# A change to a kernel

A Trainium2 kernel in raw Bass. Each change is traced through the code before it is run; then its result is given, and at the end why.

## The inputs

From the reference program:

~~~python
kernel_name = 'mk_adaln_d2_jaxref_r8_0a8568'
~~~

The reference program's inputs, by name, type and shape:

~~~text
L0_attn_x: float32 [8, 512, 128]
L0_attn_ddlerp_w: float32 [128, 128]
L0_attn_mix_r: float32 [128]
L0_attn_mix_k: float32 [128]
L0_attn_mix_v: float32 [128]
L0_attn_mix_g: float32 [128]
L0_attn_mix_w: float32 [128]
L0_attn_r_w: float32 [128, 128]
L0_attn_k_w: float32 [128, 128]
L0_attn_v_w: float32 [128, 128]
L0_attn_g_w: float32 [128, 128]
L0_attn_w_w: float32 [128, 128]
L0_attn_out_w: float32 [128, 128]
L0_attn_gn_weight: float32 [128]
L0_attn_gn_bias: float32 [128]
L0_ffn_ln_scale: float32 [128]
L0_ffn_ln_bias: float32 [128]
L0_ffn_gate_w: float32 [8, 128]
L0_ffn_Wg: float32 [8, 128, 256]
L0_ffn_Wu: float32 [8, 128, 256]
L0_ffn_Wd: float32 [8, 256, 128]
L0_ffn_sWg: float32 [128, 256]
L0_ffn_sWu: float32 [128, 256]
L0_ffn_sWd: float32 [256, 128]
L0_c: float32 [8, 128]
L0_wmod: float32 [128, 768]
L1_attn_pos_emb: float32 [1024, 128]
L1_attn_global_memory: float32 [1, 64, 128]
L1_attn_conv_w: float32 [128, 128, 4]
L1_attn_conv_b: float32 [128]
L1_attn_gate_w: float32 [256, 128]
L1_attn_gate_b: float32 [128]
L1_attn_out_w: float32 [128, 128]
L1_attn_out_b: float32 [128]
L1_ffn_Wgate: float32 [128, 8]
L1_ffn_bgate: float32 [8]
L1_ffn_W1: float32 [8, 128, 256]
L1_ffn_b1: float32 [8, 256]
L1_ffn_W2: float32 [8, 128, 256]
L1_ffn_b2: float32 [8, 256]
L1_ffn_Wg: float32 [8, 256, 256]
L1_ffn_bg: float32 [8, 256]
L1_ffn_Wl: float32 [8, 256, 256]
L1_ffn_bl: float32 [8, 256]
L1_ffn_W3: float32 [8, 256, 128]
L1_ffn_b3: float32 [8, 128]
L1_c: float32 [8, 128]
L1_wmod: float32 [128, 768]
~~~

## The kernel

This version passes the check below. Parts that the changes do not touch are left out, as marked.

~~~python
from contextlib import ExitStack
import concourse.bass as bass
from concourse import mybir
F32 = mybir.dt.float32
I32 = mybir.dt.int32
U32 = mybir.dt.uint32
ALU = mybir.AluOpType
ACT = mybir.ActivationFunctionType
AX = mybir.AxisListType.X
P = 128
NB, T = 8, 512
NT = T // P
H, DH = 16, 8
E, F = 8, 256
FC = F // P
WIN = 64
G = 64
HG = 4
NHG = H // HG
QD = HG * DH
CAP = NB * T + P
MAXB = 2 * NB * T // P + E
YPAD = 2 * NB * T
ROW = P + 2
# ... lines 25 to 32 left out
C_ID, C_CEN, C_AVG, C_ONE, C_TRI, C_HEAD, C_IOTA = 0, P, 2 * P, 3 * P, 4 * P, 5 * P, 5 * P + H
# ... lines 34 to 36 left out
NC = C_BLK + MAXB
W_DD, W_R, W_K, W_V, W_G, W_W, W_O = range(7)
M_GA, M_SB, M_CB, M_GB = range(4)
def build(nc, io):
    nc.disable_value_cache = True
    with ExitStack() as ctx:
        def sb(name, shape, dt=F32):
            return ctx.enter_context(nc.sbuf_tensor(name, shape, dt))
        def sem(name):
            return ctx.enter_context(nc.semaphore(name))
        psum = ctx.enter_context(nc.psum_tensor("bank", [P, 8, 512], F32))
        bank = [psum[:, i, :] for i in range(8)]
        consts = sb("consts", [P, NC])
        ident, center, avg = consts[:, C_ID:C_ID + P], consts[:, C_CEN:C_CEN + P], consts[:, C_AVG:C_AVG + P]
# ... lines 51 to 80 left out
        gtT = sb("gtT", [P, 2 * G])
        x = sb("x", [P, NT, P])
        X = x[:, :, :]
# ... lines 84 to 95 left out
        expT_l = [e.rearrange("p g n -> p (g n)").rearrange("p (t h k q) -> p t h k q", t=2, k=2, q=WIN) for e in expT]
        w0d_rows = w0d[:, :, :, :].rearrange("p a c n -> p (a c n)").rearrange("p (a n) -> p a n", n=T)
        lgT = [rows[:, 3:5, :], w0d_rows[:, 0:2, :]]
        oT = w0d_rows[:, 2, :]
        xhf = w0d_rows[:, 3, :].rearrange("p (t d) -> p t d", t=NT)
        h2T1 = rows[:, 8, :]
        xTs = [hT[:, 1:T + 1], wsh[:, :]]
# ... lines 103 to 106 left out
        gmk = [rows[:, 9 + i, :].rearrange("p (r k) -> p r k", r=HG) for i in range(2)]
        negmax = rows[:, 11, :]
        maxg = rows[:, 5, :].rearrange("p (t c) -> p t c", t=NT)
# ... lines 110 to 113 left out
        mods = region[0:NB, 8:12, :].rearrange("b (l x) n -> b l x n", l=2)[:, :, 0, :].rearrange("b l (k d) -> b l k d", k=4)
# ... lines 115 to 141 left out
        srt, ex = sb("srt", [P, NT, E]), sb("ex", [P, NT, E])
# ... lines 143 to 159 left out
        nrm = hh[:, 1, :].rearrange("p (l w t h c) -> p l w t h c", l=2, w=2, t=2, c=DH)
        maxl = sb("maxl", [P, NT, P])
        values_g = sb("values_g", [P, NHG, HG * (QD + DH)])
        ones_g = sb("ones_g", [P, HG * (QD + DH)])
        values_l = sb("values_l", [P, NT, H // 2, 2 * DH + 1])
        mask4, mask32 = sb("mask4", [P, HG]), sb("mask32", [P, QD])
        negmask, anymask = sb("negmask", [P, HG]), sb("anymask", [P, 1])
        pick_g, pick_l = sb("pick_g", [P, HG, P]), sb("pick_l", [P, WIN])
# ... lines 168 to 182 left out
        class Semaphores(dict):
            def __missing__(self, name):
                assert name in names, name
                self[name] = sem(name)
# ... lines 187 to 193 stand in the diff
            shape = list(ap.shape)
            shape[axis] = n
            return ap.to_broadcast(shape)
        loads = [(consts[:, :], io["consts"]), (vecs[:, :], io["vecs"]), (cT[:, :, :], io["cT"]),
# ... lines 198 to 207 left out
        xsrc, xres = rows_of(io["x"]), rows_of(io["xres"])
# ... lines 209 to 212 left out
        xout = io["out"].rearrange("b (t p) d -> b p t d", p=P)
        SCAT = 2 * NT * 16
        TAB_STEPS, Q_STEPS, MOD_STEPS = 17, 12, 6
# ... lines 216 to 222 stand in the diff
            return b * PV_STEPS + HG * (r // 2 + 1) if r < HG else b * PV_STEPS + 2 * HG + 2
# ... lines 224 to 235 stand in the diff
                body(i * 2 + (l * PASSES + 1), i, 1, False)
            body((l + 1) * PASSES - 1, PASSES // 2, 0, True)
        def experts_from(engine, l, g, h, halves):
            n = (g - l * PASSES) * 2 * HB + h * HB
            ap = tab[0:1, 1, n:n + halves * HB] if isinstance(n, int) else tab[0:1, 1, bass.ds(n, halves * HB)]
            ex = nc.values_load_multi_w_load_instructions(ap, engines=[engine], min_val=0, max_val=E - 1,
# ... lines 242 to 258 left out
        def settled(eng):
            eng.sem_inc(S["settled"], 1)
# ... lines 261 to 266 left out
        def _(sp):
# ... lines 268 to 308 left out
            def one(ap, b):
                return ap[b:b + 1] if isinstance(b, int) else ap[bass.ds(b, 1)]
            def load_a(b):
                sp.dma_start(xa, one(xsrc, b).squeeze(0)).then_inc(S["load_a"], 16)
            def front(b, p):
                pass
            def step(i, p, units, prev, nxt, prev2):
# ... lines 316 to 341 left out
            def load_front(b):
                sp.dma_start(xf, one(xres, b).squeeze(0)).then_inc(S["load_f"], 16)
                sp.dma_start(yin, one(yres, b).squeeze(0)).then_inc(S["load_f"], 16)
                sp.dma_start(mgb, one(io["mods"][0, :, M_GB * P:(M_GB + 1) * P], b).squeeze(0).partition_broadcast(P)).then_inc(S["load_f"], 16)
            def store_front(b):
                sp.wait_ge(S["c_x0"], b * 3 + 3)
                settled(sp)
# ... lines 349 to 374 stand in the diff
                       (gball, io["mods"][1, :, M_GB * P:(M_GB + 1) * P].partition_broadcast(P))]
                      + [(xall[:, b, :, :], xres[b]) for b in range(NB)])
# ... lines 377 to 383 left out
        Xf = X.rearrange("p t d -> p (t d)")
        @block.vector
        def _(v):
# ... lines 387 to 395 left out
            def router(layer, b, eps, half):
# ... lines 397 to 422 left out
                V.tensor_tensor(ex[:, :, :], srt[:, :, :], bc(srt[:, :, 0], E, 2), ALU.subtract).then_inc(S["r_sorted"], 1)
# ... lines 424 to 437 left out
            def place(layer, b):
                s = S["q_f"]
                n = [0]
                def link(ins):
# ... lines 442 to 449 stand in the diff
                for t in range(NT):
                    link(V.tensor_tensor(base[:, t + 1, :], base[:, t, :], totals[:, t, :], ALU.add))
                link(V.tensor_tensor(pos[:, :, :], ranks, base[:, 0:NT, :], ALU.add))
# ... lines 453 to 462 left out
            def tables(layer):
# ... lines 464 to 470 left out
                nbf, cum, one = tnb[:, 0, :], tnb[:, 1, :], tnb[:, 2, :]
# ... lines 472 to 490 left out
            def experts(l):
                def m(x):
                    return S["m_" + x]
                def first(h):
# ... lines 495 to 516 left out
                def last(h):
# ... lines 518 to 620 left out
            def gate(b, p):
                v.wait_ge(S["a_tg"], b + 1)
                V.scalar_tensor_tensor(out=gss[p], in0=tg, scalar=1.0, in1=bank[2][:, :], op0=ALU.add,
                                       op1=ALU.mult).then_inc(S["a_gs"], 1)
# ... lines 625 to 679 left out
            def front(b, p):
                stats_first(b)
                shift(b)
                lerp(b)
                lerp_rv(b, p)
                gate(b, p)
            def step(i, p, units, prev, nxt, prev2):
# ... lines 687 to 732 left out
            def add_front(b, p):
                v.wait_ge(S["load_f"], 48 * b + 48)
                add_experts(b, "c_x0", xf, mgb)
            def stats_front(b, p):
                ln_stats(xf, "ln1_st", b + NB, statsf, mvf)
            def positions(b, p):
                v.wait_ge(S["c_hT"], b + 1)
                V.tensor_tensor(xTs[p], xTs[p], posT[:, :], ALU.add).then_inc(S["c_xT"], 1)
            def global_keys(b, p):
                v.wait_ge(S["c_comp"], b + 1)
# ... lines 743 to 756 stand in the diff
                    v.wait_ge(S[f"c_pv{r % 2}"], pv_count(b, r))
                V.reciprocal(recg, bank[7]).then_inc(S["c_rec"], 1)
                v.wait_ge(S["c_rec"], b * REC_STEPS + 1)
# ... lines 760 to 766 stand in the diff
                v.wait_ge(S["c_rec"], b * REC_STEPS + l + 2)
                for a in range(2):
                    half = slice(a * WIN, (a + 1) * WIN)
                    V.tensor_tensor(nrm[half, l, :, :, :, :].rearrange("p w t h c -> p w (t h) c"), pv[half, :, :, a * DH:(a + 1) * DH],
                                    bc(recl[half, :, :], DH, 3), ALU.mult).then_inc(S["c_nl"], 1)
            def mix(b, p):
                v.wait_ge(S["c_tm"], b + 1)
# ... lines 774 to 777 left out
                V.scalar_tensor_tensor(out=oT, in0=eT, scalar=0.5, in1=lgT[p][:, 0, :], op0=ALU.mult,
                                       op1=ALU.add).then_inc(S["c_oT"], 1)
# ... lines 780 to 786 stand in the diff
                v.wait_ge(S["c_xh2"], 4 * b + 4)
                v.wait_ge(S["pay_free"], NB + b + 1)
# ... lines 789 to 835 stand in the diff
            V.memset(ones_g[:, :].rearrange("p (r x) -> p r x", x=QD + DH)[:, :, 0:DH], 1.0).then_inc(S["prep_v"], 1)
            v.wait_ge(S["prep_v"], MASKS - 5)
            V.tensor_copy(pick_g[:, :, :], bc(mask32[:, 0:HG], P, 2)).then_inc(S["prep_v"], 1)
            V.tensor_scalar(negmask[:, :], mask32[:, 0:HG], -1.0, None, ALU.mult).then_inc(S["prep_v"], 1)
            V.tensor_reduce(anymask[:, :], mask32[:, 0:HG], axis=AX, op=ALU.max).then_inc(S["prep_v"], 1)
# ... lines 841 to 847 stand in the diff
            for b in range(NB):
                v.wait_ge(S[f"load_y{b // 2}"], 32)
                add_experts(b, "f_x", xall[:, b, :, :], gball[:, b, :], yall[:, b, :, :, :])
        @block.gpsimd
        def _(p):
# ... lines 853 to 866 left out
            def scatter(l, b, k):
                if k == 0:
                    p.wait_ge(S["a_h2" if l == 0 else "c_h2"], 2 * b + 2)
                    p.wait_ge(S["q_f"], (b + l * NB) * Q_STEPS + Q_STEPS)
                else:
                    p.wait_ge(S["copied"], b + l * NB + 1)
                settled(p)
                for t in range(NT):
                    p.indirect_dma_start(io["slots"], bass.IndirectOffsetOnAxis(ap=slot[:, k, t:t + 1], axis=0),
                                         pay[:, k, t, :], None).then_inc(S["scattered"], 16)
            def scattered(l, b):
                p.wait_ge(S["scattered"], (b + l * NB) * SCAT + SCAT)
                p.sem_inc(S["pay_free"], 1)
# ... lines 880 to 903 left out
            def front(b, p_):
                norm_first(b)
                decay(b, p_)
            def step(i, p_, units, prev, nxt, prev2):
# ... lines 908 to 934 left out
            def norm_front(b, q):
                ln_scale("ln1_st", "ln1_rs", b + NB, vepsf, mvf, rstdf)
                normalise("c_xh1", b, xhf, xf, mvf, rstdf)
            def local_keys(b, q):
                p.wait_ge(S["c_xT"], b + 1)
                G_.tensor_tensor(xmk[q][:, 0, :], xTs[q], mask4[:, 0:1].to_broadcast([P, T]), ALU.mult).then_inc(S["c_xm"], 1)
                for r in range(1, HG):
                    G_.tensor_scalar(xmk[q][:, r, :], xTs[q], mask4[:, r:r + 1], None, ALU.mult).then_inc(S["c_xm"], 1)
            def gated_out(b):
                p.wait_ge(S["load_k"], 32 * b + 32)
                G_.tensor_tensor(owg[:, :], wo1[:, :], mrow[:, M_GA, :], ALU.mult).then_inc(S["c_owg"], 1)
                G_.tensor_tensor(obg[:, :], outb[:, :], mrow[0:1, M_GA, :], ALU.mult).then_inc(S["c_owg"], 1)
            def difference(b, q):
# ... lines 948 to 970 stand in the diff
        @block.scalar
        def _(a):
            A = nc.scalar
            a.wait_ge(S["load_w"], 16 * len(loads))
            for l in range(2):
                A.activation(siluc[:, l, :], cT[:, l, :], ACT.Silu).then_inc(S["silu_c"], 1)
# ... lines 977 to 980 left out
            def col(l, k, b):
                return modT[:, l, k, b:b + 1] if isinstance(b, int) else modT[:, l, k, bass.ds(b, 1)]
# ... lines 983 to 1011 left out
            def front(b, p):
                modulate_first(b)
                decide(b)
                key(b, p)
                decay(b, p)
                gate_tanh(b)
            def step(i, p, units, prev, nxt, prev2):
# ... lines 1019 to 1051 left out
            def experts(l):
# ... lines 1053 to 1062 left out
                def gate(h, k):
                    if l == 0:
                        a.wait_ge(m("up"), num(h, k) + 1)
                        A.activation(bG[:, k, :], bank[k][:, 0:F], ACT.Silu).then_inc(m("g"), 1)
                    else:
                        a.wait_ge(m("s2"), num(h, k) - L1 + 1)
                        A.activation(bG[:, k, :], bS[:, k, 0:F], ACT.Silu).then_inc(m("g"), 1)
                def weigh(h, k):
# ... lines 1071 to 1074 left out
                    src = bank[7][:, k * P:(k + 1) * P] if l == 0 else bYb[:, k, :]
# ... lines 1076 to 1139 left out
                    z_T((0, 1))
                passes(a, l, body)
# ... lines 1142 to 1148 stand in the diff
            def local_values(b):
                a.wait_ge(S["c_va_t"], 2 * b + 1)
                for k in range(2):
                    A.activation(values_l[:, :, :, k * DH:(k + 1) * DH],
                                 bank[6].rearrange("p (t k h c) -> p k t h c", t=NT, k=2, c=DH)[:, k, :, :, :], ACT.Copy).then_inc(S["c_va"], 1)
# ... lines 1154 to 1160 stand in the diff
            def less_max_local(b):
                a.wait_ge(S["c_max_t"], 2 * b + 2)
                for r in range(HG):
                    A.activation(negmax_l[:, r, :], bank[4], ACT.Copy, scale=negmask[:, r:r + 1]).then_inc(S["c_neg"], 1)
            def exps(b, k, first):
                a.wait_ge(S["c_E"], b * E_STEPS + (NHG * (k + 1) if k < HG else NHG * HG + 2 * NHG * (k - HG + 1)))
                if k >= 2:
                    a.wait_ge(S[f"c_pv{k % 2}"], pv_count(b, k - 2))
                elif not first:
                    a.wait_ge(S[f"c_pv{k}"], pv_count(b - 1, HG + k))
                for g in range(NHG):
                    if k < HG:
                        A.activation(expT[k % 2][:, g, :], bank[g], ACT.Exp, scale=SCALE).then_inc(S["c_exp"], 1)
                    else:
                        A.activation(expT_l[k % 2][:, :, g % 2 * HG:(g % 2 + 1) * HG, g // 2, :],
# ... lines 1176 to 1221 stand in the diff
        @block.tensor
        def _(t_):
            M = nc.tensor.matmul
            def tile(i):
                return slice(i * P, (i + 1) * P)
            def transposes(out_bank, src):
                for t in range(NT):
                    ins = nc.tensor.transpose(out_bank[:, tile(t)], src[:, t, :], ident)
                return ins
            def project(out, src, layer):
                for t in range(NT):
                    ins = M(out[:, tile(t)], src[:, tile(t)], owg[:, :], start=True, stop=layer == 0)
                    if layer == 1:
                        ins = M(out[:, tile(t)], ones1[:, :], obg[:, :], start=False, stop=True)
                return ins
            def logits(layer, h2T=h2T):
                for t in range(NT):
                    ins = M(bank[ROUTE_BANK[layer]][:, t * E:(t + 1) * E], h2T[:, tile(t)], gatec[:, layer, :], start=True, stop=True)
                return ins
# ... lines 1241 to 1248 stand in the diff
            M(bank[7][:, 0:E], avg, gatetmp[:, :], start=True, stop=True)
            M(bank[7][:, E:2 * E], lnb_bc, gate0[:, :], start=True, stop=True)
# ... lines 1251 to 1255 left out
            for l in range(2):
                M(bank[l][0:NB, 0:3 * P], siluc[:, l, :], wmod[:, l, 2 * P:5 * P], start=True, stop=True)
                M(bank[l][0:NB, 3 * P:4 * P], siluc[:, l, :], wmod[:, l, 5 * P:6 * P], start=True, stop=True).then_inc(S["mod_mm"], 1)
# ... lines 1259 to 1274 left out
            def gate(b):
                mixed(b, bank[2], W_G, 1, "a_g")
# ... lines 1277 to 1293 left out
            def front(b, p):
                first_T(b)
                decide(b)
                key(b)
                decay(b)
                gate(b)
# ... lines 1300 to 1302 left out
            def step(i, p, units, prev, nxt, prev2):
# ... lines 1304 to 1462 left out
                    z_turn((0, 1))
                passes(t_, l, body)
# ... lines 1465 to 1509 stand in the diff
            def max_T(b, src, out, count):
                t_.wait_ge(S["c_mx"], b * UNITS + count)
# ... lines 1512 to 1530 stand in the diff
                    for t in range(2):
                        for w in range(2):
                            toks = slice((2 * l + t) * P + w * WIN, (2 * l + t) * P + (w + 1) * WIN)
                            for g in range(NHG):
                                out = bank[g][w * WIN:(w + 1) * WIN, t * 2 * P:(t + 1) * 2 * P]
                                if bias:
                                    ins = M(out, pick_l[heads(g), :], negmax_l[heads(g), :, toks], start=False, stop=True, skip_group_check=True)
# ... lines 1538 to 1543 stand in the diff
                    t_.wait_ge(S["c_exp"], b * UNITS + r * NHG + g + 1)
                    M(bank[6][heads(g), :], values_g[:, g, r * QD:(r + 1) * QD], expT[r % 2][:, g, :], start=r == 0, stop=r == HG - 1)
# ... lines 1546 to 1654 stand in the diff
def kernel(**inputs):
    import numpy as np
# ... lines 1657 to 1660 left out
    ins = {}
# ... lines 1662 to 1702 left out
    io = {n: nc.dram_tensor("in_" + n, a.shape, F32, kind="ExternalInput").ap() for n, a in ins.items()}
    io["out"] = nc.dram_tensor("out_x", (NB, T, P), F32, kind="ExternalOutput").ap()
    io["xres"] = nc.dram_tensor("xres", (NB, T, P), F32, kind="Internal").ap()
    io["mods"] = nc.dram_tensor("mods", (2, NB, 4 * P), F32, kind="Internal").ap()
    io["slots"] = nc.dram_tensor("slots", (E * CAP + E * P, ROW), F32, kind="Internal").ap()
    io["y"] = nc.dram_tensor("y", (YPAD + 2 * E * P, P), F32, kind="Internal").ap()
# ... lines 1709 to 1711 left out
~~~

## The check

Each version is built for the chip and then run in the instruction-level simulator with its race detector on. The run must end, and the outputs must be finite and agree with the reference within bounds. A version can fail by a data race, a semaphore race, a deadlock, NaN or inf, wrong values, a read of memory that it has not written, or a refusal by the build. The simulator fills memory that was never written with NaN and refuses most reads of bytes that still belong to an earlier tile.

## Change 1, to the kernel above

~~~diff
--- before.py
+++ after.py
@@ -187,7 +187,7 @@
                 return self[name]
         S = Semaphores()
         R_STEPS = (19, 18)
-        ROUTE_BANK = (6, 1)
+        ROUTE_BANK, RANK_BANK = (6, 6), (6, 7)
         block = ctx.enter_context(nc.Block())
         def bc(ap, n, axis):
             ap = ap.unsqueeze(axis)
@@ -216,7 +216,9 @@
         SCALE = float(DH) ** -0.5
         SG, SL = NT * NHG, 2 * NHG
         UNITS = SG + SL
-        RING = (2, 3, 4, 5, 0, 1)
+        BANK_G = (4, 5, 4, 5, 4, 5, 4, 5, 5, 4, 5, 4, 4, 5, 4, 5)
+        BANK_L = (4, 5, 4, 5, 4, 5, 5, 4)
+        VALUES_BANK = (6, 0)
         S_STEPS, E_STEPS, PV_STEPS, REC_STEPS, NEG_STEPS, VA_STEPS = 16, 32, 10, 3, 5, 3
         MASKS = 38
         def pv_count(b, r):
@@ -224,12 +226,9 @@
         def heads(g):
             return slice(g * QD, (g + 1) * QD)
         def attention_rows(eng, front, step):
-            front(0, 0)
-            step(0, 0, True, False, True)
-            for b in range(1, NB - 1):
-                step(b, b % 2, True, True, True)
-            step(NB - 1, 1, True, True, False)
-            step(NB, 0, False, True, False)
+            front()
+            for i in range(NB + 2):
+                step(i, i % 2, i < NB, 1 <= i <= NB, i + 1 < NB, i >= 2)
         def passes(eng, l, body):
             with eng.Fori(0, PASSES // 2) as i:
                 body(i * 2 + l * PASSES, i, 0, False)
@@ -349,26 +348,23 @@
                 sp.dma_start(one(xres, b).squeeze(0), xf).then_inc(S["st_xf"], 16)
                 sp.wait_ge(S["st_xf"], b * 16 + 16)
                 settled(sp)
-            def front(b, p):
-                load_front(b)
-                store_front(b)
-            def step(i, p, units, prev, nxt):
+            def front():
+                load_front(0)
+                store_front(0)
+            def step(i, p, units, prev, nxt, prev2):
                 if nxt:
                     sp.wait_ge(S["c_xh1"], i * NT + NT)
-                    settled(sp)
                     load_front(i + 1)
                 if prev:
-                    sp.dma_start(X, one(xres, i - 1).squeeze(0)).then_inc(S["load_k"], 16)
+                    sp.dma_start(X, xres[i - 1]).then_inc(S["load_k"], 16)
                     sp.dma_start(mrow[:, :, :].rearrange("p k d -> p (k d)"),
-                                 one(io["mods"][1, :, :], i - 1).squeeze(0).partition_broadcast(P)).then_inc(S["load_k"], 16)
+                                 io["mods"][1, i - 1, :].partition_broadcast(P)).then_inc(S["load_k"], 16)
                 if nxt:
                     store_front(i + 1)
                 if prev:
                     sp.wait_ge(S["c_h2"], (i - 1) * 2 + 2)
-                    settled(sp)
-                    sp.dma_start(one(xres, i - 1).squeeze(0), X).then_inc(S["st_x1"], 16)
+                    sp.dma_start(xres[i - 1], X).then_inc(S["st_x1"], 16)
                     sp.wait_ge(S["st_x1"], (i - 1) * 16 + 16)
-                    settled(sp)
             attention_rows(sp, front, step)
             sp.wait_ge(S["q_f"], 2 * NB * Q_STEPS)
             blocks(1, "load_bias", [(bgl[:, :, :], io["bgl"].partition_broadcast(P)), (b3, io["b3"].partition_broadcast(P)),
@@ -442,8 +438,8 @@
                     n[0] += 1
                     ins.then_inc(s, 1)
                     v.wait_ge(s, (b + layer * NB) * Q_STEPS + n[0])
-                ranks = bank[ROUTE_BANK[layer]][:, 64:64 + NT * E].rearrange("p (t e) -> p t e", e=E)
-                totals = bank[ROUTE_BANK[layer]][:, 128:128 + NT * E].rearrange("p (t e) -> p t e", e=E)
+                ranks = bank[RANK_BANK[layer]][:, 64:64 + NT * E].rearrange("p (t e) -> p t e", e=E)
+                totals = bank[RANK_BANK[layer]][:, 128:128 + NT * E].rearrange("p (t e) -> p t e", e=E)
                 link(V.tensor_copy(pay[:, :, :, P + 1].bitcast(U32), dcur[:, :, :]))
                 link(V.tensor_scalar(dcur[:, :, :], dcur[:, :, :], 2.0 * T, None, ALU.add))
                 v.wait_ge(S["q_p"], b + layer * NB + 1)
@@ -743,14 +739,14 @@
                 V.tensor_tensor(gmk[p], bc(gtT[:, :], HG, 1), bc(mask4[:, :], 2 * G, 2), ALU.mult).then_inc(S["c_gm"], 1)
             def max_global(b, n):
                 t, g = n // NHG, n % NHG
-                v.wait_ge(S[f"c_S{t % 2}"], b * S_STEPS + NHG * (t // 2 + 1))
-                V.tensor_reduce(maxg[:, t, g * QD:g * QD + HG], bank[RING[n % 6]].rearrange("p (h k) -> p h k", h=HG),
+                v.wait_ge(S[f"c_S{n % 2}"], b * S_STEPS + n // 2 + 1)
+                V.tensor_reduce(maxg[:, t, g * QD:g * QD + HG], bank[BANK_G[n]].rearrange("p (h k) -> p h k", h=HG),
                                 axis=AX, op=ALU.max).then_inc(S["c_mx"], 1)
             def max_local(b, m):
                 l, g = m // NHG, m % NHG
                 v.wait_ge(S[f"c_S{m % 2}"], b * S_STEPS + 2 * NHG + 2 * (m // 2 + 1))
                 V.tensor_reduce(maxl[:, 2 * l:2 * l + 2, g * QD:g * QD + HG],
-                                bank[4 + m % 2].rearrange("p (t h k) -> p t h k", t=2, h=HG),
+                                bank[BANK_L[m]].rearrange("p (t h k) -> p t h k", t=2, h=HG),
                                 axis=AX, op=ALU.max).then_inc(S["c_mx"], 1)
             def norm_global(b, p):
                 for r in (HG - 2, HG - 1):
@@ -760,7 +756,7 @@
                 V.tensor_tensor(lgT[p][:, 0, :], bank[6], recg, ALU.mult).then_inc(S["c_ng"], 1)
             def norm_local(b, l, first):
                 v.wait_ge(S[f"c_pv{l}"], pv_count(b, HG + l))
-                pv = psum[:, 4 + 2 * l:6 + 2 * l, 0:H * (2 * DH + 1)].rearrange("p w (h c) -> p w h c", c=2 * DH + 1)
+                pv = psum[:, VALUES_BANK[l]:VALUES_BANK[l] + 2, 0:H * (2 * DH + 1)].rearrange("p w (h c) -> p w h c", c=2 * DH + 1)
                 if l or not first:
                     v.wait_ge(S["c_ntr"], b * 2 + l)
                 V.reciprocal(recl[:, :, :], pv[:, :, :, 2 * DH]).then_inc(S["c_rec"], 1)
@@ -780,7 +776,7 @@
             def residual(b, p):
                 v.wait_ge(S["load_k"], 32 * b + 32)
                 v.wait_ge(S["c_proj"], b + 1)
-                V.tensor_tensor(Xf, Xf, bank[6], ALU.add).then_inc(S["c_x"], 1)
+                V.tensor_tensor(Xf, Xf, bank[5], ALU.add).then_inc(S["c_x"], 1)
                 v.wait_ge(S["c_x"], b + 1)
                 ln_stats(X, "ln2_st", b + NB)
             def modulate(b, p):
@@ -789,47 +785,59 @@
                 V.tensor_tensor(h2, xh[:, :, :], bc(mrow[:, M_CB, :], NT, 1), ALU.mult).then_inc(S["c_h2"], 1)
                 v.wait_ge(S["c_h2"], 2 * b + 1)
                 V.tensor_tensor(h2, h2, bc(mrow[:, M_SB, :], NT, 1), ALU.add).then_inc(S["c_h2"], 1)
-            def front(b, p):
-                add_front(b, p)
-                stats_front(b, p)
-                positions(b, p)
-                global_keys(b, p)
-            def step(i, p, units, prev, nxt):
+            def front():
+                add_front(0, 0)
+                stats_front(0, 0)
+                positions(0, 0)
+                global_keys(0, 0)
+            def step(i, p, units, prev, nxt, prev2):
                 b, q = i - 1, 1 - p
-                if prev:
-                    norm_local(b, 1, False)
-                if units:
-                    for n in range(SG):
-                        max_global(i, n)
+                if nxt:
+                    add_front(i + 1, q)
+                    stats_front(i + 1, q)
+                if units:
+                    max_local(i, 0)
+                    max_local(i, 1)
+                if prev2:
+                    router(1, i - 2, 0.0, 1)
+                    place(1, i - 2)
+                if units:
+                    max_local(i, 2)
+                    max_local(i, 3)
                 if prev:
                     mix(b, q)
                 if units:
-                    max_local(i, 0)
-                    max_local(i, 1)
+                    max_local(i, 4)
+                    max_local(i, 5)
+                if nxt:
+                    positions(i + 1, q)
+                if units:
+                    max_local(i, 6)
                 if prev:
                     residual(b, q)
                 if units:
-                    max_local(i, 2)
-                    max_local(i, 3)
-                if nxt:
-                    add_front(i + 1, q)
-                    stats_front(i + 1, q)
-                if units:
-                    for m in range(4, SL):
-                        max_local(i, m)
+                    max_local(i, 7)
+                if nxt:
+                    global_keys(i + 1, q)
+                if units:
+                    norm_global(i, p)
+                if nxt:
+                    for n in range(8):
+                        max_global(i + 1, n)
                 if prev:
                     modulate(b, q)
-                if units:
-                    norm_global(i, p)
-                if nxt:
-                    positions(i + 1, q)
-                    global_keys(i + 1, q)
+                if nxt:
+                    max_global(i + 1, 8)
+                    max_global(i + 1, 9)
                 if units:
                     norm_local(i, 0, not prev)
+                if nxt:
+                    for n in range(10, SG):
+                        max_global(i + 1, n)
+                if units:
+                    norm_local(i, 1, False)
                 if prev:
                     router(1, b, 0.0, 0)
-                    router(1, b, 0.0, 1)
-                    place(1, b)
             V.memset(maxg, 0.0).then_inc(S["prep_v"], 1)
             V.tensor_reduce(mask4[:, :], headmask.rearrange("p (g r) -> p r g", r=HG), axis=AX, op=ALU.max).then_inc(S["prep_v"], 1)
             V.tensor_reduce(mask32[:, :], ident.rearrange("p (g x) -> p x g", x=QD), axis=AX, op=ALU.max).then_inc(S["prep_v"], 1)
@@ -841,7 +849,10 @@
             v.wait_ge(S["prep_v"], MASKS - 1)
             V.tensor_copy(pick_l[:, :], anymask[:, 0:1].to_broadcast([P, WIN])).then_inc(S["prep_v"], 1)
             v.wait_ge(S["prep_v"], MASKS)
-            attention_rows(v, front, step)
+            front()
+            for n in range(SG):
+                max_global(0, n)
+            attention_rows(v, lambda: None, step)
             tables(1)
             experts(1)
             v.wait_ge(S["load_x"], 16 * (1 + NB))
@@ -948,23 +959,26 @@
                 p.wait_ge(S["c_nev"], b * 4 + 4)
                 p.wait_ge(S["c_ng"], b + 1)
                 G_.tensor_tensor(dT, lgT[q][:, 1, :], lgT[q][:, 0, :], ALU.subtract).then_inc(S["c_dl"], 1)
-            def front(b, q):
-                norm_front(b, q)
-                local_keys(b, q)
-            def step(i, q, units, prev, nxt):
+            def front():
+                norm_front(0, 0)
+                local_keys(0, 0)
+            def step(i, q, units, prev, nxt, prev2):
                 b, q_ = i - 1, 1 - q
+                if nxt:
+                    norm_front(i + 1, q_)
                 if prev:
                     gated_out(b)
                     difference(b, q_)
+                if prev2:
+                    scatter(1, i - 2, 0)
+                    scatter(1, i - 2, 1)
+                if prev:
                     ln_scale("ln2_st", "ln2_rs", b + NB)
                     normalise("c_xh2", b)
-                if nxt:
-                    norm_front(i + 1, q_)
+                if prev2:
+                    scattered(1, i - 2)
+                if nxt:
                     local_keys(i + 1, q_)
-                if prev:
-                    scatter(1, b, 0)
-                    scatter(1, b, 1)
-                    scattered(1, b)
             p.wait_ge(S["prep_v"], MASKS)
             attention_rows(p, front, step)
             results(1)
@@ -1142,7 +1156,7 @@
             experts(0)
             def modulate_front(b, p):
                 a.wait_ge(S["c_tr"], b + 1)
-                A.activation(xTs[p], bank[5], ACT.Identity, scale=col(1, 1, b), bias=col(1, 0, b)).then_inc(S["c_hT"], 1)
+                A.activation(xTs[p], bank[4], ACT.Identity, scale=col(1, 1, b), bias=col(1, 0, b)).then_inc(S["c_hT"], 1)
             def compressed(b):
                 a.wait_ge(S["c_conv"], b + 1)
                 A.activation(gtT[:, 0:G], bank[5][:, 0:G], ACT.Identity, bias=vec(V_CONVB)).then_inc(S["c_comp"], 1)
@@ -1154,7 +1168,7 @@
             def global_values(b):
                 a.wait_ge(S["c_va_t"], 2 * b + 2)
                 A.activation(values_g[:, :, :].rearrange("p g (r x) -> p g r x", x=QD + DH)[:, :, :, 0:DH],
-                             bank[7][:, 0:P].rearrange("p (g r c) -> p g r c", g=NHG, c=DH), ACT.Copy).then_inc(S["c_va"], 1)
+                             bank[4][:, 0:P].rearrange("p (g r c) -> p g r c", g=NHG, c=DH), ACT.Copy).then_inc(S["c_va"], 1)
             def less_max_global(b):
                 a.wait_ge(S["c_max_t"], 2 * b + 1)
                 A.activation(negmax, bank[7], ACT.Copy, scale=-1.0).then_inc(S["c_neg"], 1)
@@ -1176,46 +1190,50 @@
                                      bank[g].rearrange("p (t r q) -> p t r q", t=2, r=HG), ACT.Exp, scale=SCALE).then_inc(S["c_exp"], 1)
             def mixed_T(b, p, l):
                 a.wait_ge(S["c_ntr"], b * 2 + l + 1)
-                src = bank[0][0:WIN, :].rearrange("p (w t k q) -> p k w t q", w=2, t=2, k=2)
+                src = bank[5][0:WIN, :].rearrange("p (w t k q) -> p k w t q", w=2, t=2, k=2)
                 for k in range(2):
                     dst = lgT[p][k * WIN:(k + 1) * WIN, 1, :].rearrange("p (l t w q) -> p l w t q", l=2, t=2, w=2)
                     A.activation(dst[:, l, :, :, :], src[:, k, :, :, :], ACT.Copy).then_inc(S["c_nev"], 1)
             def gate_tanh(b):
                 a.wait_ge(S["c_gate"], b + 1)
                 A.activation(tT, bank[6], ACT.Tanh, scale=0.5, bias=gnv[:, 2:3]).then_inc(S["c_tm"], 1)
-            def front(b, p):
-                modulate_front(b, p)
-                compressed(b)
-            def step(i, p, units, prev, nxt):
+            def front():
+                modulate_front(0, 0)
+                compressed(0)
+            def step(i, p, units, prev, nxt, prev2):
                 b, q = i - 1, 1 - p
-                if prev:
-                    mixed_T(b, q, 0)
-                    mixed_T(b, q, 1)
-                if units:
+                if units:
+                    less_max_global(i)
                     local_values(i)
                     global_values(i)
                 if prev:
+                    mixed_T(b, q, 1)
+                if units:
+                    exps(i, 0, not prev)
+                if prev:
                     gate_tanh(b)
-                if units:
-                    less_max_global(i)
-                    for k in range(HG):
-                        exps(i, k, not prev)
+                if prev2:
+                    a.wait_ge(S["r_sorted"], i - 2 + NB + 1)
+                    A.activation(ex[:, :, :], ex[:, :, :], ACT.Exp).then_inc(S["r_exp"], 1)
+                if units:
+                    exps(i, 1, not prev)
+                    exps(i, 2, not prev)
+                if nxt:
+                    modulate_front(i + 1, q)
+                if units:
+                    exps(i, 3, not prev)
+                if nxt:
+                    compressed(i + 1)
+                if units:
                     less_max_local(i)
-                if nxt:
-                    modulate_front(i + 1, q)
-                if units:
                     exps(i, HG, not prev)
+                    exps(i, HG + 1, not prev)
                 if prev:
                     second_copy(1, b)
                     a.wait_ge(S["c_h2p"], b + 1)
                     A.activation(h2T1, bank[4], ACT.Copy).then_inc(S["c_h2T"], 1)
-                if nxt:
-                    compressed(i + 1)
-                if units:
-                    exps(i, HG + 1, not prev)
-                if prev:
-                    a.wait_ge(S["r_sorted"], b + NB + 1)
-                    A.activation(ex[:, :, :], ex[:, :, :], ACT.Exp).then_inc(S["r_exp"], 1)
+                if units:
+                    mixed_T(i, p, 0)
             a.wait_ge(S["prep_v"], MASKS)
             attention_rows(a, front, step)
             experts(1)
@@ -1241,8 +1259,8 @@
             def rank(l, b):
                 t_.wait_ge(S["q_m"], b + l * NB + 1)
                 ms = msum[:, :, :].rearrange("p t e -> p (t e)")
-                M(bank[ROUTE_BANK[l]][:, 64:64 + NT * E], consts[:, C_TRI:C_TRI + P], ms, start=True, stop=True)
-                M(bank[ROUTE_BANK[l]][:, 128:128 + NT * E], consts[:, C_ONE:C_ONE + P], ms, start=True, stop=True).then_inc(S["q_p"], 1)
+                M(bank[RANK_BANK[l]][:, 64:64 + NT * E], consts[:, C_TRI:C_TRI + P], ms, start=True, stop=True)
+                M(bank[RANK_BANK[l]][:, 128:128 + NT * E], consts[:, C_ONE:C_ONE + P], ms, start=True, stop=True).then_inc(S["q_p"], 1)
             t_.wait_ge(S["load_w"], 16 * len(loads))
             t_.wait_ge(S["prep_v"], 30)
             t_.wait_ge(S["silu_c"], 2)
@@ -1465,45 +1483,51 @@
             experts(0)
             def front_T(b):
                 t_.wait_ge(S["c_xh1"], 4 * b + 4)
-                transposes(bank[5], xhf).then_inc(S["c_tr"], 1)
+                transposes(bank[4], xhf).then_inc(S["c_tr"], 1)
             def compress(b, p):
                 t_.wait_ge(S["c_xT"], b + 1)
                 for k in range(4):
                     ins = M(bank[5][:, 0:G], convw[:, k, :], xTs[p][:, k:4 * G:4], start=k == 0, stop=k == 3)
                 ins.then_inc(S["c_conv"], 1)
-            def local_values(b, p, first):
-                if not first:
-                    t_.wait_ge(S["c_nl"], b * 4)
+            def local_values(b, p):
                 for t in range(NT):
                     ins = nc.tensor.transpose(bank[6][:, tile(t)], xTs[p][:, tile(t)], ident)
                 ins.then_inc(S["c_va_t"], 1)
             def global_values(b):
-                nc.tensor.transpose(bank[7][:, 0:P], gtT[:, :], ident).then_inc(S["c_va_t"], 1)
-            def score_global(b, p, n, first):
+                nc.tensor.transpose(bank[4][:, 0:P], gtT[:, :], ident).then_inc(S["c_va_t"], 1)
+            def score_global(b, p, n, prev):
                 t, g = n // NHG, n % NHG
                 if n == 0:
                     t_.wait_ge(S["c_gm"], b + 1)
-                if n >= 6:
-                    t_.wait_ge(S["c_mx"], b * UNITS + n - 5)
-                elif not first:
-                    if n < 2:
-                        t_.wait_ge(S["c_exp"], b * UNITS - 1 + n)
-                    elif n < 4:
-                        t_.wait_ge(S["c_nl"], b * 4 - 2)
-                    elif n == 4:
-                        t_.wait_ge(S["c_nev"], b * 4)
-                    else:
-                        t_.wait_ge(S["q_f"], (b + (NB - 1)) * Q_STEPS)
-                M(bank[RING[n % 6]], xTs[p][heads(g), tile(t)], gmk[p][heads(g), :, :], start=True, stop=True).then_inc(S[f"c_S{t % 2}"], 1)
-            def score_local(b, p, m):
+                    if b:
+                        t_.wait_ge(S["c_neg"], (b - 1) * NEG_STEPS + NEG_STEPS)
+                elif n == 1:
+                    t_.wait_ge(S["c_comp"], b + 1)
+                elif n == 9 and prev:
+                    t_.wait_ge(S["c_h2T"], b - 1)
+                elif n == 13 and b:
+                    t_.wait_ge(S["c_nev"], (b - 1) * 4 + 2)
+                else:
+                    last = max(w for w in range(n) if BANK_G[w] == BANK_G[n])
+                    t_.wait_ge(S["c_mx"], b * UNITS + last + 1)
+                M(bank[BANK_G[n]], xTs[p][heads(g), tile(t)], gmk[p][heads(g), :, :], start=True, stop=True).then_inc(S[f"c_S{n % 2}"], 1)
+            def score_local(b, p, m, nxt):
                 l, g = m // NHG, m % NHG
                 if m == 0:
                     t_.wait_ge(S["c_xm"], b * HG + HG)
-                t_.wait_ge(S["c_mx"], b * UNITS + SG - 1 + m)
+                    t_.wait_ge(S["c_va"], b * VA_STEPS + VA_STEPS)
+                elif m == 1:
+                    if b:
+                        t_.wait_ge(S["c_nev"], b * 4)
+                elif m == 7 and nxt:
+                    t_.wait_ge(S["c_hT"], b + 2)
+                else:
+                    last = max(w for w in range(m) if BANK_L[w] == BANK_L[m])
+                    t_.wait_ge(S["c_mx"], b * UNITS + SG + last + 1)
                 for t in range(2):
                     for w in range(2):
                         toks = slice((2 * l + t) * P + w * WIN, (2 * l + t) * P + (w + 1) * WIN)
-                        ins = M(bank[4 + m % 2][w * WIN:(w + 1) * WIN, t * 2 * P:(t + 1) * 2 * P], xTs[p][heads(g), toks],
+                        ins = M(bank[BANK_L[m]][w * WIN:(w + 1) * WIN, t * 2 * P:(t + 1) * 2 * P], xTs[p][heads(g), toks],
                                 xmk[p][heads(g), :, toks], start=True, stop=True)
                         if t:
                             ins.then_inc(S[f"c_S{m % 2}"], 1)
@@ -1512,19 +1536,19 @@
                 for t in range(NT):
                     ins = nc.tensor.transpose(out[:, tile(t)], src[:, t, :], ident)
                 ins.then_inc(S["c_max_t"], 1)
-            def again_global(b, p, r):
+            def again_global(b, p, r, bias):
                 for g in range(NHG):
-                    if r == 0:
-                        t_.wait_ge(S["c_mx"], b * UNITS + 11 + g)
-                    else:
+                    if bias:
+                        M(bank[g], pick_g[heads(g), r, :], negmax[heads(g), :], start=False, stop=True).then_inc(S["c_E"], 1)
+                        continue
+                    if r:
                         t_.wait_ge(S["c_exp"], b * UNITS + (r - 1) * NHG + g + 1)
+                    elif b and g < 2:
+                        t_.wait_ge(S["c_nl"], b * 4)
+                    elif b:
+                        t_.wait_ge(S["c_exp"], b * UNITS)
                     M(bank[g], gmk[p][heads(g), r, :], xTs[p][heads(g), :], start=True, stop=False)
-                if r == 0:
-                    t_.wait_ge(S["c_neg"], b * NEG_STEPS + 1)
-                for g in range(NHG):
-                    M(bank[g], pick_g[heads(g), r, :], negmax[heads(g), :], start=False, stop=True).then_inc(S["c_E"], 1)
             def again_local(b, p, l):
-                t_.wait_ge(S["c_exp"], b * UNITS + (HG + l) * NHG)
                 for bias in range(2):
                     if bias and l == 0:
                         t_.wait_ge(S["c_neg"], b * NEG_STEPS + NEG_STEPS)
@@ -1538,6 +1562,8 @@
                                     if t:
                                         ins.then_inc(S["c_E"], 1)
                                 else:
+                                    if t == 0 and w == 0:
+                                        t_.wait_ge(S["c_exp"], b * UNITS + (HG + l - 1) * NHG + g + 1)
                                     M(out, xTs[p][heads(g), toks], xmk[p][heads(g), :, toks], start=t == 0, stop=False, skip_group_check=True)
             def attend_global(b, r):
                 for g in range(NHG):
@@ -1546,109 +1572,147 @@
                 for g in range(NHG):
                     M(bank[7][heads(g), :], ones_g[:, r * QD:(r + 1) * QD], expT[r % 2][:, g, :], start=r == 0,
                       stop=r == HG - 1).then_inc(S[f"c_pv{r % 2}"], 1)
-            def attend_local(b, l):
-                t_.wait_ge(S["c_exp"], b * UNITS + (HG + l) * NHG + NHG)
-                for t in range(2):
-                    for h in range(H // 2):
-                        o = (t * (H // 2) + h) * (2 * DH + 1)
-                        for w in range(2):
-                            ins = M(bank[4 + 2 * l + w][:, o:o + 2 * DH + 1], expT_l[l][w * WIN:(w + 1) * WIN, t, h, :, :].rearrange("p k q -> p (k q)"),
-                                    values_l[w * WIN:(w + 1) * WIN, 2 * l + t, h, :], start=True, stop=True)
-                            if t and h == H // 2 - 1:
-                                ins.then_inc(S[f"c_pv{l}"], 1)
+            def attend_local(b, l, t):
+                if t == 0:
+                    t_.wait_ge(S["c_exp"], b * UNITS + (HG + l) * NHG + NHG)
+                for h in range(H // 2):
+                    o = (t * (H // 2) + h) * (2 * DH + 1)
+                    for w in range(2):
+                        ins = M(bank[VALUES_BANK[l] + w][:, o:o + 2 * DH + 1], expT_l[l][w * WIN:(w + 1) * WIN, t, h, :, :].rearrange("p k q -> p (k q)"),
+                                values_l[w * WIN:(w + 1) * WIN, 2 * l + t, h, :], start=True, stop=True)
+                        if t and h == H // 2 - 1:
+                            ins.then_inc(S[f"c_pv{l}"], 1)
             def turn_out(b, l):
                 t_.wait_ge(S["c_nl"], b * 4 + 2 * l + 2)
                 if l:
                     t_.wait_ge(S["c_nev"], b * 4 + 2)
                 for w in range(2):
                     for t in range(2):
-                        ins = M(bank[0][0:WIN, tile(w * 2 + t)], nrm[:, l, w, t, :, :].rearrange("p h c -> p (h c)"), ident, start=True, stop=True)
+                        ins = M(bank[5][0:WIN, tile(w * 2 + t)], nrm[:, l, w, t, :, :].rearrange("p h c -> p (h c)"), ident, start=True, stop=True)
                 ins.then_inc(S["c_ntr"], 1)
             def gate(b, q):
                 t_.wait_ge(S["c_nev"], b * 4 + 4)
                 t_.wait_ge(S["c_ng"], b + 1)
                 M(bank[6], gwT[:, 0, :], lgT[q][:, 1, :], start=True, stop=False)
                 M(bank[6], gwT[:, 1, :], lgT[q][:, 0, :], start=False, stop=True).then_inc(S["c_gate"], 1)
-            def front(b, p):
-                front_T(b)
-                compress(b, p)
-            def step(i, p, units, prev, nxt):
+            def front():
+                front_T(0)
+                compress(0, 0)
+                for n in range(SG):
+                    score_global(0, 0, n, False)
+            def step(i, p, units, prev, nxt, prev2):
                 b, q = i - 1, 1 - p
                 if units:
-                    for n in range(4):
-                        score_global(i, p, n, not prev)
+                    t_.wait_ge(S["c_mx"], i * UNITS + SG)
+                    max_T(i, maxg, bank[7], SG)
+                    again_global(i, p, 0, False)
                 if prev:
                     turn_out(b, 1)
                 if units:
-                    local_values(i, p, not prev)
+                    if prev2:
+                        t_.wait_ge(S["r_sorted"], i - 2 + NB + 1)
+                    local_values(i, p)
                     global_values(i)
-                    for n in range(4, 8):
-                        score_global(i, p, n, not prev)
+                    t_.wait_ge(S["c_neg"], i * NEG_STEPS + 1)
+                    again_global(i, p, 0, True)
+                    score_local(i, p, 0, nxt)
+                    score_local(i, p, 1, nxt)
+                if prev2:
+                    rank(1, i - 2)
+                if prev:
+                    gate(b, q)
+                if units:
+                    again_global(i, p, 1, False)
+                    again_global(i, p, 1, True)
+                    score_local(i, p, 2, nxt)
+                    score_local(i, p, 3, nxt)
+                    if prev:
+                        t_.wait_ge(S["c_tm"], b + 1)
+                    if prev2:
+                        t_.wait_ge(S["q_f"], (i - 2 + NB) * Q_STEPS + Q_STEPS)
+                    attend_global(i, 0)
+                    again_global(i, p, 2, False)
+                    again_global(i, p, 2, True)
+                    score_local(i, p, 4, nxt)
+                    score_local(i, p, 5, nxt)
+                if nxt:
+                    t_.wait_ge(S["c_mx"], i * UNITS + SG + 5)
+                    front_T(i + 1)
+                if units:
+                    attend_global(i, 1)
+                    again_global(i, p, 3, False)
+                    again_global(i, p, 3, True)
+                    score_local(i, p, 6, nxt)
+                    score_local(i, p, 7, nxt)
                 if prev:
                     if units:
-                        t_.wait_ge(S["c_va"], i * VA_STEPS + 2)
-                    gate(b, q)
-                if units:
-                    for n in range(8, SG):
-                        score_global(i, p, n, not prev)
-                    t_.wait_ge(S["c_va"], i * VA_STEPS + VA_STEPS)
-                    max_T(i, maxg, bank[7], SG)
-                    again_global(i, p, 0)
-                    score_local(i, p, 0)
-                    score_local(i, p, 1)
-                if prev:
+                        t_.wait_ge(S["c_mx"], i * UNITS + SG + 7)
                     t_.wait_ge(S["c_owg"], 2 * b + 2)
                     t_.wait_ge(S["c_oT"], b + 1)
-                    project(bank[6], oT, 1).then_inc(S["c_proj"], 1)
-                if units:
-                    again_global(i, p, 1)
-                    score_local(i, p, 2)
-                    score_local(i, p, 3)
+                    project(bank[5], oT, 1).then_inc(S["c_proj"], 1)
+                if units:
+                    attend_global(i, 2)
+                    max_T(i, maxl, bank[4], UNITS)
+                if nxt:
                     if prev:
                         t_.wait_ge(S["c_x"], b + 1)
-                    else:
-                        t_.wait_ge(S["c_va"], i * VA_STEPS + 2)
-                    attend_global(i, 0)
-                    again_global(i, p, 2)
-                    score_local(i, p, 4)
-                    score_local(i, p, 5)
-                    attend_global(i, 1)
-                    again_global(i, p, 3)
-                    score_local(i, p, 6)
-                    score_local(i, p, 7)
-                    attend_global(i, 2)
-                    max_T(i, maxl, bank[4], UNITS)
+                    compress(i + 1, q)
+                if units:
                     attend_global(i, 3)
-                if nxt:
-                    front_T(i + 1)
-                if units:
                     again_local(i, p, 0)
+                if nxt:
+                    score_global(i + 1, q, 0, prev)
+                    score_global(i + 1, q, 1, prev)
+                if units:
+                    again_local(i, p, 1)
+                if nxt:
+                    score_global(i + 1, q, 2, prev)
+                    score_global(i + 1, q, 3, prev)
+                if units:
+                    t_.wait_ge(S["c_ng"], i + 1)
+                    attend_local(i, 0, 0)
+                if nxt:
+                    score_global(i + 1, q, 4, prev)
+                    score_global(i + 1, q, 5, prev)
+                if units:
+                    attend_local(i, 0, 1)
+                if nxt:
+                    score_global(i + 1, q, 6, prev)
+                    score_global(i + 1, q, 7, prev)
                 if prev:
-                    if units:
+                    if nxt:
+                        t_.wait_ge(S["c_mx"], (i + 1) * UNITS + 7)
+                    elif units:
                         t_.wait_ge(S["c_neg"], i * NEG_STEPS + NEG_STEPS)
                     t_.wait_ge(S["c_h2"], 2 * b + 2)
                     transposes(bank[4], h2).then_inc(S["c_h2p"], 1)
-                if units:
-                    again_local(i, p, 1)
-                if nxt:
-                    compress(i + 1, q)
-                if units:
-                    if prev:
-                        t_.wait_ge(S["c_h2T"], b + 1)
-                    if nxt:
-                        t_.wait_ge(S["c_comp"], i + 2)
-                    attend_local(i, 0)
+                if nxt:
+                    score_global(i + 1, q, 8, prev)
+                if units:
+                    attend_local(i, 1, 0)
+                if nxt:
+                    score_global(i + 1, q, 9, prev)
+                    score_global(i + 1, q, 10, prev)
+                if units:
+                    attend_local(i, 1, 1)
+                if nxt:
+                    score_global(i + 1, q, 11, prev)
+                    t_.wait_ge(S["c_mx"], (i + 1) * UNITS + 11)
+                if units:
+                    turn_out(i, 0)
+                if nxt:
+                    score_global(i + 1, q, 12, prev)
                 if prev:
+                    if units:
+                        t_.wait_ge(S["c_nl"], i * 4 + 2)
+                    else:
+                        t_.wait_ge(S["c_tm"], b + 1)
                     t_.wait_ge(S["c_h2T"], b + 1)
-                    if units:
-                        t_.wait_ge(S["c_exp"], i * UNITS + (HG + 1) * NHG + 2)
                     logits(1, h2T1).then_inc(S["c_lg"], 1)
-                if units:
-                    t_.wait_ge(S["c_ng"], i + 1)
-                    attend_local(i, 1)
-                    turn_out(i, 0)
-                if prev:
-                    rank(1, b)
+                if nxt:
+                    score_global(i + 1, q, 13, prev)
+                    score_global(i + 1, q, 14, prev)
+                    score_global(i + 1, q, 15, prev)
             t_.wait_ge(S["prep_v"], MASKS)
             attention_rows(t_, front, step)
             experts(1)
~~~

### Trace

1. The hunks in diff order:
   - ROUTE_BANK[1] goes from 1 to 6. RANK_BANK is (6, 7).
   - RING is replaced by BANK_G, BANK_L and VALUES_BANK.
   - `attention_rows` gives steps 0..9 with a new `prev2`.
   - SP loses some `settled` calls and uses integer indices.
   - `place` and `rank` use RANK_BANK.
   - Vector: the max, PV and projection banks move, the step is reordered, and layer-1 routing is split over two steps.
   - GpSimd: the scatter runs one step later.
   - Scalar: banks 4 and 5 are used, and the step is reordered.
   - PE: new banks, waits and interleaving. Global scores of row i+1 are made in step i.

2. Trip counts. Step 0 has units and nxt, step 1 adds prev, and steps 2..6 have everything. Step 7 loses nxt, step 8 has prev and prev2, and step 9 has prev2 only. `place(1, i - 2)` therefore covers rows 0..7. `second_copy` and `modulate` cover rows 0..7 in steps 1..8. Each row is served once.

3. Score counts. Global scores add 8 to each `c_S` parity. Four local scores of each parity add 2 each, another 8, so S_STEPS is 16. `max_global` waits `b * S_STEPS + n // 2 + 1`, and `max_local` starts at 8. For b=1, n=15 that is 24 on c_S1, exactly the last global increment. `c_mx` goes 16 globals then 8 locals per row, and PE and Vector use the same order.

4. Bank 4, n=0,2,4,6,9,11,12,14. n=0 follows `less_max_local` through c_neg 5b. n=2,4,6 wait for the previous maximum. The h2 transposes wait c_mx +7, so n=6 has been read. n=9 waits c_h2T >= b-1, which for row i+1 is i, the copy of row i-1. n=9 in step 0 has prev false and uses last=6. n=11, 12 and 14 wait for 9, 11 and 12.

5. Bank 5, n=1,3,5,7,8,10,13,15. n=1 follows `compressed`. n=8 waits +8 and n=10 waits +9. `turn_out(i, 0)` waits +11, so n=10 is read. n=13 waits c_nev 4(b-1)+2, the two reads by `mixed_T(i, p, 0)`. n=15 waits for 13. For b=0, n=13 uses last=10. No overlap.

6. Local scores. m=0 needs c_va 3(b+1), so bank 4's global values are read. m=1 needs c_nev 4b, so bank 5's turned output is read. `front_T` waits +5 locals, which covers m=4. m=7 waits c_hT i+2. `project` into bank 5 waits +7, which covers m=6. In step 0, does `compress` overwrite m=6 unread? The preceding `max_T(i, maxl, bank[4], UNITS)` waits for all 24 maxima, so it does not.

7. Banks 0..3. Row 0's `again_global` follows c_mx 16, reached by Vector after `experts(0)`. For b>0, c_nl 4b frees banks 0 and 1 from `norm_local(b-1, 1)`, and c_exp 24b frees the others. Later r waits the preceding exponential on the same g. `again_local` waits (HG+l-1)*4+g+1 at the first t,w for each g. `attend_local(i, 1, 0)` waits c_exp +24 before writing banks 0 and 1.

8. Banks 6 and 7. `max_T(maxg)` writes 7 after c_mx 24i+16. Vector makes that increment after `norm_local(i-1, 0)` has read both banks. `local_values` waits r_sorted for i-2. `gate` follows the c_va wait in m=0. `rank` follows the c_neg wait. `attend_global(i, 0)` waits c_tm and q_f, so `gate_tanh` has read 6 and `place` has read 7. `attend_local(i, 0)` waits c_ng. `logits` waits c_nl 4i+2.

9. Step 8 has no units, so the r_sorted wait is skipped. Does `gate(7)` overwrite row 6's logits? `rank(1, 6)` precedes it and waits q_m for row 6. If that increment follows the sort on Vector, as its use of the selection mask implies, the logits are consumed. Its increment line is omitted. Row 7's logits go to bank 6 after c_tm 8.

10. PV counts: c_pv0 gets 4+4 from r=0,2 and 2 from l=0, total 10; parity 1 is the same. Splitting `attend_local` by t keeps the increments at t=1. For recl, l=0 waits c_ntr 2b and l=1 waits 2b+1, so one buffer suffices.

11. SBUF lifetimes. maxg of row i+1 is written only after a c_S increment that follows `max_T(i, maxg, ...)` in PE order. The Trainium skill's TensorE page states that MATMULs start and complete in program order. gmk, xTs, xmk and lgT alternate by parity. `ex` of row i-1 is rewritten at the end of step i, after half 1 of row i-2. gtT is rewritten after c_conv, behind `global_values(i)`. negmax is rewritten after c_max_t, behind row i-1's bias matmuls.

12. Payload. `modulate(b)` waits pay_free NB+b+1. The printed increments before it are NB+b, the last being `scattered(1, i - 2)`. The old order has the same printed deficit of one and ran, so an omitted initial increment supplies it. GpSimd runs both scatters, normalises and then completes `scattered`, none of which needs this row's `modulate`. No cycle closes there.

13. SP. X for i-1 is loaded after the previous row's c_h2 and st_x1 waits. xf for i+1 is loaded after c_xh1 4i+4, and row i's store had finished in the step before. The removed `settled` calls only increment a semaphore, and no printed line waits on it. The DMA completion waits remain, as the skill's DMA page requires.

14. Cross-engine cycle in the middle of a step. PE issues `project`, then attend 2, then the local `max_T`. Vector does `residual` before `max_local(i, 7)`, but m=7 and `project` are both issued before PE waits for it. Scalar's `compressed` needs `compress`, which waits c_x from that `residual`. Progress follows. The later `modulate` follows `max_global` 7, whose score was issued. n=9 waits on Scalar's copy, fed by h2 transposes already issued.

15. Routing cycle. PE has `rank(1, i-2)` before `gate(b, q)`. Scalar has `gate_tanh(b)` before the `ex` exponential. A deadlock would close only if q_m came after the r_exp wait in `router`. Those lines, 424 to 437, are left out. msum counts the selected experts and needs the sorted logits, not the softmax weights, so nothing printed makes q_m depend on r_exp. This stays the one open risk.

16. Weighing. The printed bank handovers, counts and lifetimes all close. The riskiest new access is `rank` in bank 7 between `max_T` and `attend_global`. It is closed by the c_neg wait before it and `t_.wait_ge(S["q_f"], (i - 2 + NB) * Q_STEPS + Q_STEPS)` after it. The leading alternative is the deadlock of step 15. The forecast is that the version passes.

Verdict before the run: it passes the check (chance of passing: 72 in 100).

### Result

The version passed the check.

## Why change 1 passed

A near version failed with a data race:

~~~text
PsumBankConflict: PSUM bank conflict (core 0): PE WRITE(bank) and the earlier Activation READ(bank) both use PSUM bank 5, partitions 0-31, and nothing orders them: the earlier instruction is Activation instruction #745 and engine PE is only synchronized with Activation instructions through #743.
Prior Instruction I-10500 : ACT Activation out=[dt.float32@w0d_set+131584:[[2048, 64], [64, 2], [128, 2], [1, 64]]] in=[dt.float32@bank_set+2624:[[4096, 64], [128, 4], [1, 64]], 0, 1, 0] func=ActivationFunctionType.Copy  update:S[c_nev]++1
[cut]
~~~

From that version to this one:

~~~diff
--- before.py
+++ after.py
@@ -1585,4 +1585,6 @@
             def turn_out(b, l):
                 t_.wait_ge(S["c_nl"], b * 4 + 2 * l + 2)
+                if l:
+                    t_.wait_ge(S["c_nev"], b * 4 + 2)
                 for w in range(2):
                     for t in range(2):
~~~

The easiest place to break is bank 5 at the turned local outputs. `turn_out(b, 0)` fills it, Scalar's `mixed_T(i, p, 0)` copies it out, and `turn_out(b, 1)` overwrites it in the next step. The line that keeps this right is `t_.wait_ge(S["c_nev"], b * 4 + 2)` under `if l:`.

The near version lacks only that wait. Its message pairs a PE write with an earlier Activation Copy of bank 5. The input offset 2624 is 5*512+64, the `k` = 1 half. The output offset 131584 is 64*2048+512, so `l` = 0 in the `w0d_rows` copy of `lgT`, an odd row. The PE instruction is not named.

For rows 0 to 6, PE already waits for the same count before `score_global` n = 13 of the following row. Row 7 has no following row, so step 8 reaches `turn_out(7, 1)` with only `c_nl` 32, which Vector increments. Row 7 is therefore the likely pair. The restored wait asks for `c_nev` 30: 28 from seven rows plus the two copies.

The deciding rule is in the message and the Trainium skill's PSUM page: two engines on one bank and quadrant must be ordered. The kernel before the change had this wait too, on bank 0.

On a chip. No chip run of this version is shown, and a pass in the simulator leaves that open.

The trace in hindsight. The forecast was right. Step 5 came nearest, with the n = 13 wait on `c_nev` 4(b-1)+2. That wait orders the `mixed_T` reads for rows 0 to 6 only. The trace never quoted the wait inside `turn_out`, which row 7 needs, and step 16 named `rank` in bank 7 as the riskiest access instead.

Steps 9, 12 and 15 rested on left-out lines: the place of the `q_m` increment, the initial `pay_free` increment, and the independence of `q_m` from `r_exp`. The pass settles that no deadlock arises from the last two in the simulator, and that the checker found no unordered access around row 6's logits.

When a pipeline is interleaved across rows and a PSUM bank is reused, trace the last row separately: a wait supplied by the next row's work is absent there, so unless something else already orders the overwriting PE instruction after the read, that order has to be added, for example by its own wait on the reader's semaphore.
